# A change to a kernel

A Trainium2 kernel in raw Bass. Each change is traced through the code before it is run; then its result is given, and at the end why.

## The inputs

From the reference program:

~~~python
kernel_name = 'mk_gnn_resnorm_d1_gnn_r8_9e3543'
~~~

The reference program's inputs, by name, type and shape:

~~~text
x: float32 [384, 1024]
src: int32 [6144]
dst: int32 [6144]
edge_type_5: int32 [6144]
L0_gnn_edge_type_weights: float32 [4]
L0_gnn_wq: float32 [1024, 1024]
L0_gnn_bq: float32 [1024]
L0_gnn_wk: float32 [1024, 1024]
L0_gnn_bk: float32 [1024]
L0_gnn_wv: float32 [1024, 1024]
L0_gnn_bv: float32 [1024]
L0_gnn_wiq: float32 [1024, 1024]
L0_gnn_biq: float32 [1024]
L0_gnn_wik: float32 [1024, 1024]
L0_gnn_bik: float32 [1024]
L0_gnn_wiv: float32 [1024, 1024]
L0_gnn_biv: float32 [1024]
L0_gnn_wo: float32 [1024, 1024]
L0_gnn_bo: float32 [1024]
~~~

## The kernel

This version passes the check below. Parts that the changes do not touch are left out, as marked.

~~~python
from contextlib import ExitStack
import concourse.bass as bass
import numpy as np
from concourse import mybir
F32 = mybir.dt.float32
F32R = mybir.dt.float32r
BF16 = mybir.dt.bfloat16
FP16 = mybir.dt.float16
I32 = mybir.dt.int32
ACT = mybir.ActivationFunctionType
ALU = mybir.AluOpType
AX_X = mybir.AxisListType.X
ds = bass.ds
P = 128
N = 384
NT = N // P
F = 1024
KT = F // P
HEADS = 16
D = F // HEADS
PAIRS = HEADS // 2
HALF = 512
ETYPES = 4
LN_EPS = 1e-5
E = 6144
CHUNKS = E // P
GC = 8
GROUPS = CHUNKS // GC
GE = GC * P
PACK = 8
DH = N // PACK
RING = 4
L1_TILES = 3 * KT
IV_TILE = L1_TILES
PAIR_TILE = IV_TILE + KT
WO_TILE = PAIR_TILE + 2 * PAIRS
TILES = WO_TILE + KT
LAST_TILES = TILES - RING
SCORE_PLACES = (1, 3, 4)
LEAD = 2
POOL_COLS = 896
FIRST_COLS = 448
WARM_UP = 22
HALVES = (slice(0, HALF), slice(HALF, F))
V2_PIECES = [[(2 * n + h, HALVES[h]) for h in range(2)] for n in range(NT)]
OUT_PIECES = [[(6, HALVES[0]), (7, HALVES[1])], [(0, HALVES[0]), (1, HALVES[1])],
              [(3, HALVES[0]), (4, slice(HALF, F - HALF // 2)), (2, slice(F - HALF // 2, F))]]
NEG = -3.0e38
SCALE = 1.0 / 8.0
BITS = slice(0, DH)
CODES = slice(DH, 2 * DH)
def gnn_layer(nc, x_t, x_rows, weights, bias_cols, bias_rows, edge_weights, edge_cols, edge_rows,
              key_rows, src_rows, out):
    with ExitStack() as ctx:
        def sb(name, shape, dt):
            return ctx.enter_context(nc.sbuf_tensor(name, shape, dt))
        def sem(name):
            return ctx.enter_context(nc.semaphore(name))
        x_hi, x_lo = sb("x_hi", [P, KT, N], F32R), sb("x_lo", [P, KT, N], F32R)
        att_hi, att_lo = x_hi, x_lo
# ... lines 61 to 63 left out
        pt_hi, pt_lo = h_hi[:, V0 + 4:V0 + 7, :], h_lo[:, V0 + 4:V0 + 7, :]
        w_raw = sb("w_raw", [P, RING, F], F32)
        w_hi, w_lo = sb("w_hi", [P, RING, F], F32R), sb("w_lo", [P, RING, F], F32R)
        v2 = sb("v2", [P, NT, F], F32)
        vp_hi, vp_lo = sb("vp_hi", [P, 2, NT, 3 * D], F32R), sb("vp_lo", [P, 2, NT, 3 * D], F32R)
        probs = sb("probs", [P, 2 * NT, N], F32)
        mask = sb("mask", [P, NT, N], F32)
        ident = sb("ident", [P, P], F32)
        res = sb("res", [P, NT, F], F32)
        row = sb("row", [P, F], F32)
# ... lines 74 to 76 left out
        mean_var = sb("mean_var", [P, NT, 2], F32)
        std = sb("std", [P, NT], F32)
        rstd, shift = sb("rstd", [P, NT], F32), sb("shift", [P, NT], F32)
        v2_flat = v2[:, :, :].rearrange("p a b -> p (a b)")
        h_hi_flat, h_lo_flat = (h[:, :, :].rearrange("p b n -> p (b n)") for h in (h_hi, h_lo))
        def w_part(t, s, cols):
            if isinstance(t, int) and t >= LAST_TILES:
                place = slice((t - LAST_TILES) * F + cols.start, (t - LAST_TILES) * F + cols.stop)
                return h_hi_flat[:, place], h_lo_flat[:, place]
            return w_hi[:, s, cols], w_lo[:, s, cols]
        def x_raw(s):
            return v2_flat[:, 2 * N * s:2 * N * (s + 1)].rearrange("p (k n) -> p k n", k=2)
# ... lines 89 to 107 left out
        iota_i = sb("iota_i", [P, N], I32)
# ... lines 109 to 112 left out
        mov = sb("mov", [P, GC, 2 * DH], BF16)
# ... lines 114 to 120 left out
        tab_i = sb("tab_i", [P, NT, DH], I32)
        ident4 = sb("ident4", [P, P], F32)
        diag = picked.rearrange("p c d -> p (c d)").rearrange("p (t n) -> p t n", t=NT)
        field = probs[:, 0:NT, :].bitcast(I32).rearrange("p t (d r) -> p t d r", r=PACK)
        pick1 = probs[:, 0:NT, :]
        codes = probs[:, NT:2 * NT, :]
        bank = [ctx.enter_context(nc.psum_tensor(f"bank{i}", [P, HALF], F32)) for i in range(8)]
        acc = bank[6:8]
        score_bank = [bank[i] for i in (0, 1, 2, 3, 4, 0)]
        pt_bank = [bank[i] for i in (3, 4, 2)]
        gather_ps = bank[5][:, 0:GC * DH].rearrange("p (c d) -> p c d", c=GC)
        scatter_ps, last_scatter_ps = (b[:, 0:NT * 2 * DH].rearrange("p (t d) -> p t d", t=NT)
                                       for b in (bank[4], acc[1]))
        def v_pair(a):
            return v2[:, :, ds(a * P, P)].rearrange("p n (h d) -> p n h d", h=2)
        def v_split(vp, par):
            return vp[:, par, :, :].rearrange("p n (z d) -> p n z d", z=3)[:, :, 0:3:2, :]
        raw_loaded = [sem(f"raw_loaded{s}") for s in range(RING)]
        x_loaded = [sem(f"x_loaded{s}") for s in range(4)]
        small_loaded = sem("small_loaded")
# ... lines 141 to 149 left out
        acc_free = sem("acc_free")
# ... lines 151 to 156 left out
        soft_a, soft_b, soft_pos = sem("soft_a"), sem("soft_b"), sem("soft_pos")
        mask_built = sem("mask_built")
        v2_acc, v2_ready = sem("v2_acc"), sem("v2_ready")
        vp_hi_done, vp_lo_done = sem("vp_hi_done"), sem("vp_lo_done")
        scores_seen = sem("scores_seen")
        scores_ready, masked, exp_done, probs_ready = (
            sem(n) for n in ("scores_ready", "masked", "exp_done", "probs_ready"))
        pt_ready, pt_hi_done, pt_lo_done, pv_done = (
            sem(n) for n in ("pt_ready", "pt_hi_done", "pt_lo_done", "pv_done"))
        att_hi_done, att_lo_done = sem("att_hi_done"), sem("att_lo_done")
        res_ready = sem("res_ready")
        y_ready, var_ready, std_ready, rstd_ready, left_ready, right_ready = (
            sem(n) for n in ("y_ready", "var_ready", "std_ready", "rstd_ready", "left_ready", "right_ready"))
        stored = sem("stored")
        dve_step = sem("dve_step")
        act_step = sem("act_step")
# ... lines 173 to 175 left out
        def _(sp):
            def first_tile(s):
                sp.dma_start(w_raw[:, s, :], weights[s, :, :]).then_inc(raw_loaded[s], 16)
            def load_tile(t, s):
                sp.wait_ge(w_hi_done, t - RING + 1)
                sp.wait_ge(w_lo_dve, t - RING + 1)
                sp.wait_ge(w_lo_pool, t - RING + 1)
                sp.dma_start(w_raw[:, s, :], weights[ds(t, 1), :, :].rearrange("a p n -> (a p) n"))\
                  .then_inc(raw_loaded[s], 16)
            def load_rows(g, slot):
                sp.dma_start(keyb[:, slot, :], key_rows[ds(g, 1), :].to_broadcast([P, GE]))\
                  .then_inc(rows_loaded, 16)
                sp.dma_start(srcb[:, slot, :], src_rows[ds(g, 1), :].to_broadcast([P, GE]))\
                  .then_inc(rows_loaded, 16)
            first_tile(0)
            for p in range(4):
                sp.dma_start(x_raw(p), x_t[:, 2 * p:2 * p + 2, :]).then_inc(x_loaded[p], 16)
            first_tile(1)
            sp.dma_start(bcol[:, :], bias_cols).then_inc(small_loaded, 16)
            sp.dma_start(ew[:, :], edge_weights.to_broadcast([P, ETYPES])).then_inc(small_loaded, 16)
            sp.wait_ge(edge_prep, 1)
            sp.dma_start(key_rows.rearrange("g (c e) -> (g c) e", e=P), er_key[:, :]).then_inc(scratch_stored, 16)
            sp.dma_start(src_rows.rearrange("g (c e) -> (g c) e", e=P), er_src[:, :]).then_inc(scratch_stored, 16)
            first_tile(2)
            sp.wait_ge(scratch_stored, 32)
            load_rows(0, 0)
            first_tile(3)
            sp.dma_start(row[:, :], bias_rows[0:1, :].to_broadcast([P, F])).then_inc(biv_loaded, 16)
            with sp.Fori(1, GROUPS) as g:
                sp.wait_ge(rows_loaded, 32 * g)
                sp.wait_ge(mov_ready, g)
                load_rows(g, ds(g % 2, 1))
                for s in range(RING):
                    load_tile(4 * g + s, s)
            with sp.Fori(GROUPS, TILES // RING) as g:
                for s in range(RING):
                    load_tile(4 * g + s, s)
            for n in range(NT):
                for h, ready in enumerate((left_ready, right_ready)):
                    half = slice(h * HALF, (h + 1) * HALF)
                    sp.wait_ge(ready, n + 1)
                    sp.dma_start(out[n * P:(n + 1) * P, half], res[:, n, half]).then_inc(stored, 16)
            sp.wait_ge(stored, 16 * 2 * NT)
        @block.gpsimd
        def _(pool):
            nc.gpsimd.iota(iota_i[:, :], pattern=[[1, N]], base=0, channel_multiplier=0).then_inc(consts, 1)
            nc.gpsimd.iota(node_i[:, :], pattern=[[P, NT]], base=0, channel_multiplier=1).then_inc(consts, 1)
            nc.gpsimd.memset(later[:, :], 1.0).then_inc(pool_step, 1)
            nc.gpsimd.memset(ident[:, :], 0.0).then_inc(pool_step, 1)
            pool.wait_ge(pool_step, 2)
            nc.gpsimd.affine_select(out=later[:, :], in_=later[:, :], compare_op=ALU.is_gt, fill=0.0, base=0,
                                    pattern=[[1, GE]], channel_multiplier=-1).then_inc(consts, 1)
            nc.gpsimd.affine_select(out=ident[:, :], in_=ident[:, :], compare_op=ALU.not_equal, fill=1.0, base=0,
                                    pattern=[[1, P]], channel_multiplier=-1).then_inc(consts, 1)
            for t in range(LEAD):
                pool.wait_ge(w_hi_done, t + 1)
                nc.gpsimd.tensor_tensor(w_lo[:, t, 0:FIRST_COLS], w_raw[:, t, 0:FIRST_COLS],
                                        w_hi[:, t, 0:FIRST_COLS].bitcast(F32), ALU.subtract).then_inc(w_lo_pool, 1)
            def low_part(t, s):
                pool.wait_ge(w_hi_done, t + 1)
                hi, lo = w_part(t, s, slice(0, POOL_COLS))
                nc.gpsimd.tensor_tensor(lo, w_raw[:, s, 0:POOL_COLS], hi.bitcast(F32), ALU.subtract)\
                    .then_inc(w_lo_pool, 1)
            def v_low(a, par):
                pool.wait_ge(vp_hi_done, a + 1)
                for n in range(NT):
                    ins = nc.gpsimd.tensor_tensor(v_split(vp_lo, par)[:, n, :, :], v_pair(a)[:, n, :, :],
                                                  v_split(vp_hi, par)[:, n, :, :].bitcast(F32), ALU.subtract)
                ins.then_inc(vp_lo_done, 1)
            with pool.Fori(0, (PAIR_TILE - IV_TILE + L1_TILES) // RING) as g:
                for s in range(RING):
                    low_part(RING * g + (s + LEAD), (s + LEAD) % RING)
            def step(j, par):
                t = PAIR_TILE + 2 * j
                s0 = (2 * par + LEAD) % RING
                if not (isinstance(j, int) and j == 0):
                    v_low(j - 1, 1 - par)
                low_part(t + LEAD, s0)
                low_part(t + LEAD + 1, s0 + 1)
            step(0, 0)
            step(1, 1)
            pool.wait_ge(res_loaded, 16)
            pool.wait_ge(bo_loaded, 16)
            for n in range(NT):
                nc.gpsimd.tensor_tensor(res[:, n, :], res[:, n, :], row[:, :], ALU.add).then_inc(res_ready, 1)
            with pool.Fori(1, PAIRS // 2) as jj:
                step(2 * jj, 0)
                step(2 * jj + 1, 1)
            step(PAIRS, 0)
            for t in range(LAST_TILES, TILES):
                low_part(t, t % RING)
        @block.scalar
        def _(act):
            act.dma_start(er[:, :, :], edge_rows).then_inc(edges_loaded, 16)
            act.dma_start(ec[:, :, :], edge_cols).then_inc(edges_loaded, 16)
            act.wait_ge(consts_dve, 1)
            nc.scalar.activation(std[:, 0:1], ident4[:, 0:1], ACT.Copy)
            def high_part(t, s, raws):
                act.wait_ge(raw_loaded[s], 16 * raws)
                nc.scalar.activation(w_part(t, s, slice(0, F))[0], w_raw[:, s, :], ACT.Copy).then_inc(w_hi_done, 1)
            def split(t, s, raws):
                act.wait_ge(tile_done, t - RING + 1)
                high_part(t, s, raws)
            high_part(0, 0, 1)
            for s in range(4):
                act.wait_ge(x_loaded[s], 16)
                nc.scalar.activation(x_hi[:, 2 * s:2 * s + 2, :], x_raw(s), ACT.Copy).then_inc(x_hi_done, 1)
            high_part(1, 1, 1)
            act.wait_ge(small_loaded, 32)
            act.wait_ge(consts_dve, 2)
            def group(g, first=False):
                for s in range(RING):
                    t = RING * g + s
                    high_part(t + LEAD, (s + LEAD) % RING, g + 1 + (s + LEAD) // RING)
                    act.wait_ge(tile_done, t + 1)
                    nc.scalar.activation(h_hi[:, ds(t, 1), :].rearrange("p a n -> p (a n)"), acc[s % 2][:, 0:N],
                                         ACT.Identity, bias=bcol[:, ds(t, 1)]).then_inc(acc_hi, 1)
# ... lines 293 to 302 left out
                    if s == 3:
                        for c in range(2):
                            act.wait_ge(act_step, 2 * g + 2)
                            part = edge_hot[:, GC // 2 * c:GC // 2 * (c + 1), :]
                            ins = nc.scalar.activation(part, part, ACT.Relu, bias=1.0, scale=-1.0)
# ... lines 308 to 311 left out
            nc.scalar.activation(ew_abs[:, :], ew[:, :], ACT.Abs).then_inc(act_step, 1)
            act.wait_ge(act_step, 2 * GROUPS + 1)
            nc.scalar.activation(ew_exp[:, :], ew_abs[:, :], ACT.Exp, scale=-1.0).then_inc(act_step, 1)
            act.wait_ge(act_step, 2 * GROUPS + 2)
            nc.scalar.activation(ew_ln[:, :], ew_exp[:, :], ACT.Ln, bias=1.0).then_inc(soft_a, 1)
            for t in range(IV_TILE, PAIR_TILE):
                split(t + LEAD, (t + LEAD) % RING, (t + LEAD) // RING + 1)
            def evacuate(t, u, slot, which):
                act.wait_ge(tile_done, t + 1)
                nc.scalar.activation(qk_hi[:, 2 * slot + which, :], acc[which][:, 0:N], ACT.Identity,
                                     bias=bcol[:, ds(u, 1)]).then_inc(acc_hi, 1)
            def att_high(a):
                act.wait_ge(pv_done, 2 * NT * (a + 1))
                nc.scalar.activation(att_hi[:, ds(a, 1), :].rearrange("p a n -> p (a n)"), bank[5][:, 0:N],
                                     ACT.Copy).then_inc(att_hi_done, 1)
            def v_high(a, par):
                nc.scalar.activation(v_split(vp_hi, par), v_pair(a), ACT.Copy).then_inc(vp_hi_done, 1)
            def exps(a, tiles=range(2 * NT)):
                for i in tiles:
                    act.wait_ge(masked, 2 * NT * a + (i + 1))
                    nc.scalar.activation(probs[:, i, :], probs[:, i, :], ACT.Exp, bias=neg_max[:, i:i + 1],
                                         scale=-1.0, accum_out=row_sum[:, i:i + 1]).then_inc(exp_done, 1)
            def pt_high(a, groups):
                for g in groups:
                    act.wait_ge(pt_ready, 2 * NT * a + (g + 1))
                    if g >= NT:
                        act.wait_ge(pv_done, 2 * NT * a + (g - NT + 1))
                    nc.scalar.activation(pt_hi[:, g % 3, :], pt_bank[g % 3][:, 0:N], ACT.Copy)\
                        .then_inc(pt_hi_done, 1)
            def step(j, par, first=0):
                t = PAIR_TILE + 2 * j
                a = j - 1
                s0 = (2 * par + LEAD) % RING
                raws = (t + LEAD) // RING + 1 if isinstance(j, int) else first
                attend = not (isinstance(j, int) and j < 1)
                split(t + LEAD, s0, raws)
                if attend:
                    if isinstance(j, int) and a == 0:
                        act.wait_ge(v2_ready, 2 * NT)
                        act.dma_start(res[:, :, :], x_rows).then_inc(res_loaded, 16)
                        act.dma_start(row[:, :], bias_rows[1:2, :].to_broadcast([P, F])).then_inc(bo_loaded, 16)
                    v_high(a, 1 - par)
                    if not (isinstance(j, int) and j < 2):
                        att_high(a - 1)
                    exps(a)
                evacuate(t, L1_TILES + 2 * j, par, 0)
                if attend:
                    pt_high(a, range(2 * NT - 1))
                evacuate(t + 1, L1_TILES + 1 + 2 * j, par, 1)
                if attend:
                    pt_high(a, range(2 * NT - 1, 2 * NT))
                split(t + LEAD + 1, s0 + 1, raws)
            step(0, 0)
            step(1, 1)
            with act.Fori(1, PAIRS // 2) as jj:
                step(2 * jj, 0, first=jj + (PAIR_TILE + LEAD) // RING + 1)
                step(2 * jj + 1, 1, first=jj + (PAIR_TILE + 2 + LEAD) // RING + 1)
            a = PAIRS - 1
            split(WO_TILE + 2, 2, (WO_TILE + 2) // RING + 1)
            v_high(a, 1)
            att_high(a - 1)
            exps(a, range(0, 3))
            split(WO_TILE + 3, 3, (WO_TILE + 3) // RING + 1)
            exps(a, range(3, 6))
            pt_high(a, (0, 1))
            act.wait_ge(tile_done, WO_TILE)
            for i in range(RING):
                if i == 2:
                    pt_high(a, (4, 5))
                if i == 3:
                    att_high(a)
                high_part(LAST_TILES + i, i, LAST_TILES // RING + 1)
                if i == 0:
                    pt_high(a, (2, 3))
            for n in range(NT):
                act.wait_ge(var_ready, n + 1)
                nc.scalar.activation(std[:, n:n + 1], mean_var[:, n, 1:2], ACT.Sqrt, bias=LN_EPS)\
                    .then_inc(std_ready, 1)
                act.wait_ge(rstd_ready, n + 1)
                right = res[:, n, HALF:F]
                nc.scalar.activation(right, right, ACT.Identity, bias=shift[:, n:n + 1], scale=rstd[:, n:n + 1])\
                    .then_inc(right_ready, 1)
        @block.vector
        def _(dve):
            steps = [0, 0]
            def then_settle(ins):
                steps[1] += 1
                ins.then_inc(dve_step, 1)
                dve.wait_ge(dve_step, steps[0] + steps[1])
            def new_part(before):
                steps[0], steps[1] = before, 0
            nc.vector.memset(ident4[:, :], 0.0).then_inc(consts_dve, 1)
            nc.vector.memset(vp_hi[:, :, :, D:2 * D].bitcast(F32), 0.0)
            nc.vector.memset(vp_lo[:, :, :, D:2 * D].bitcast(F32), 0.0).then_inc(acc_free, 2)
            nc.vector.memset(table[:, :, :], 0.0).then_inc(gathered, 1)
            nc.vector.memset(one_i[:, :], 1).then_inc(mov_ready, 1)
            dve.wait_ge(edges_loaded, 32)
            then_settle(nc.vector.tensor_copy(er_src[:, :], er[:, 0, :]))
            nc.vector.scalar_tensor_tensor(out=er_key[:, :], in0=er[:, 0, :], scalar=float(N), in1=er[:, 1, :],
                                           op0=ALU.mult, op1=ALU.add).then_inc(edge_prep, 1)
            def low_part(t, s, cols=POOL_COLS):
                dve.wait_ge(w_hi_done, t + 1)
                hi, lo = w_part(t, s, slice(cols, F))
                nc.vector.tensor_tensor(lo, w_raw[:, s, cols:F], hi.bitcast(F32), ALU.subtract)\
                    .then_inc(w_lo_dve, 1)
# ... lines 417 to 452 left out
            def count_later(g, slot, chunks):
                for c in chunks:
                    n = GE - P * c
                    dve.wait_ge(dve_step, steps[0] + steps[1] - 2)
                    steps[1] += 1
                    nc.vector.scalar_tensor_tensor(
                        out=unread[:, c % 3, 0:n], in0=keyb[:, slot, P * c:GE].rearrange("p a e -> p (a e)"),
                        scalar=key[:, ds(GC * g + c, 1)], in1=later[:, 0:n],
                        op0=ALU.is_equal, op1=ALU.mult, accum_out=n_later[:, c:c + 1]).then_inc(dve_step, 1)
# ... lines 462 to 483 left out
            def add_to_table(g, sums):
                dve.wait_ge(scattered, g)
                then_settle(nc.vector.tensor_tensor(table[:, :, :], sums, table[:, :, :], ALU.add))
                nc.vector.tensor_copy(table_bits[:, :, :], table[:, :, BITS]).then_inc(table_ready, 1)
            def evacuate(t, s):
                dve.wait_ge(acc_hi, t + 1)
                nc.vector.scalar_tensor_tensor(
                    out=h_lo[:, ds(t, 1), :].rearrange("p a n -> p (a n)"), in0=acc[s % 2][:, 0:N],
                    scalar=bcol[:, ds(t, 1)],
                    in1=h_hi[:, ds(t, 1), :].rearrange("p a n -> p (a n)").bitcast(F32),
                    op0=ALU.add, op1=ALU.subtract).then_inc(acc_free, 1)
# ... lines 495 to 514 left out
            STEPS_PER_GROUP = 6 + GC
# ... lines 516 to 520 left out
            def lows(t):
                low_part(t + LEAD, (t + LEAD) % RING)
# ... lines 523 to 554 left out
            for n in range(NT):
                for h in range(2):
# ... lines 557 to 560 left out
                    nc.vector.tensor_tensor(v2[:, n, h * HALF:(h + 1) * HALF], bank[2 * n + h][:, :],
                                            row[:, h * HALF:(h + 1) * HALF], ALU.add).then_inc(v2_ready, 1)
            def evacuate_pair(u, slot, which):
                dve.wait_ge(acc_hi, u + 1)
                nc.vector.scalar_tensor_tensor(
                    out=qk_lo[:, 2 * slot + which, :], in0=acc[which][:, 0:N], scalar=bcol[:, ds(u, 1)],
                    in1=qk_hi[:, 2 * slot + which, :].bitcast(F32),
                    op0=ALU.add, op1=ALU.subtract).then_inc(acc_free, 1)
            def att_low(a):
                dve.wait_ge(att_hi_done, a + 1)
                nc.vector.tensor_tensor(att_lo[:, ds(a, 1), :].rearrange("p a n -> p (a n)"), bank[5][:, 0:N],
                                        att_hi[:, ds(a, 1), :].rearrange("p a n -> p (a n)").bitcast(F32),
                                        ALU.subtract).then_inc(att_lo_done, 1)
            def mask_scores(a, i):
                dve.wait_ge(scores_ready, 2 * NT * a + (i + 1))
                dve.sem_inc(scores_seen, 1)
                nc.vector.tensor_tensor_reduce(out=probs[:, i, :], in0=score_bank[i][:, 0:N], in1=mask[:, i // 2, :],
                                               scale=-SCALE, scalar=3.0e38, op0=ALU.add, op1=ALU.min,
                                               accum_out=neg_max[:, i:i + 1]).then_inc(masked, 1)
            def normalise(a, tiles):
                dve.wait_ge(exp_done, 2 * NT * a + (tiles[-1] + 1))
                cols = slice(tiles[0], tiles[-1] + 1)
                then_settle(nc.vector.reciprocal(row_inv[:, cols], row_sum[:, cols]))
                for i in tiles:
                    nc.vector.tensor_scalar(probs[:, i, :], probs[:, i, :], row_inv[:, i:i + 1], None,
                                            ALU.mult).then_inc(probs_ready, 1)
            def pt_low(a, groups):
                for g in groups:
                    dve.wait_ge(pt_hi_done, 2 * NT * a + (g + 1))
                    nc.vector.tensor_tensor(pt_lo[:, g % 3, :], pt_bank[g % 3][:, 0:N],
                                            pt_hi[:, g % 3, :].bitcast(F32), ALU.subtract)\
                        .then_inc(pt_lo_done, 1)
            def softmax(a):
                if not (isinstance(a, int) and a == 0):
                    dve.wait_ge(pt_ready, 2 * NT * a)
                mask_scores(a, 0)
                mask_scores(a, 1)
                if not (isinstance(a, int) and a == 0):
                    att_low(a - 1)
                mask_scores(a, 2)
                mask_scores(a, 3)
                normalise(a, (0, 1))
                mask_scores(a, 4)
                mask_scores(a, 5)
                normalise(a, (2, 3))
                normalise(a, (4,))
                normalise(a, (5,))
            def step(j, par):
                t = PAIR_TILE + 2 * j
                a = j - 1
                s0 = (2 * par + LEAD) % RING
                attend = not (isinstance(j, int) and j < 1)
                low_part(t + LEAD, s0)
                if attend:
                    softmax(a)
                evacuate_pair(L1_TILES + 2 * j, par, 0)
                if attend:
                    pt_low(a, range(2 * NT - 1))
                evacuate_pair(L1_TILES + 1 + 2 * j, par, 1)
                if attend:
                    pt_low(a, range(2 * NT - 1, 2 * NT))
                low_part(t + LEAD + 1, s0 + 1)
            SOFTMAX_STEPS = 4
            step(0, 0)
            step(1, 1)
# ... lines 626 to 637 left out
            for i in range(RING):
                if i == 2:
                    pt_low(a, (4, 5))
                if i == 3:
                    att_low(a)
                low_part(LAST_TILES + i, i)
                if i == 0:
                    pt_low(a, (2, 3))
            dve.wait_ge(res_ready, NT)
            for n in range(NT):
                for i, (b, cols) in enumerate(OUT_PIECES[n]):
                    part = res[:, n, cols]
                    dve.wait_ge(y_ready, 2 * n + i + 1)
                    then_settle(nc.vector.tensor_tensor(part, bank[b][:, 0:cols.stop - cols.start], part, ALU.add))
                    ins = nc.vector.bn_stats(stats[:, n, 6 * i:6 * i + 6], part)
                then_settle(ins)
                nc.vector.bn_aggr(mean_var[:, n, :], stats[:, n, 0:6 * i + 6]).then_inc(var_ready, 1)
                dve.wait_ge(std_ready, n + 1)
                then_settle(nc.vector.reciprocal(rstd[:, n:n + 1], std[:, n:n + 1]))
                nc.vector.scalar_tensor_tensor(out=shift[:, n:n + 1], in0=mean_var[:, n, 0:1], scalar=-1.0,
                                               in1=rstd[:, n:n + 1], op0=ALU.mult, op1=ALU.mult)\
                    .then_inc(rstd_ready, 1)
                left = res[:, n, 0:HALF]
                nc.vector.tensor_scalar(left, left, mean_var[:, n, 0:1], rstd[:, n:n + 1],
                                        ALU.subtract, ALU.mult).then_inc(left_ready, 1)
        @block.tensor
        def _(pe):
            def tile_ready(t):
                pe.wait_ge(w_lo_dve, t + 1)
                pe.wait_ge(w_lo_pool, t + 1)
            def by_outputs(out_ps, s, k, moving_hi, moving_lo):
                cols = slice(k * P, (k + 1) * P)
                pe.matmul(out_ps, w_hi[:, s, cols], moving_hi, start=(k == 0), stop=False)
                pe.matmul(out_ps, w_hi[:, s, cols], moving_lo, start=False, stop=False)
                return pe.matmul(out_ps, w_lo[:, s, cols], moving_hi, start=False, stop=(k == KT - 1))
# ... lines 673 to 682 left out
            def gather(g):
                pe.wait_ge(table_ready, g)
                pe.wait_ge(at_ready, g)
                for c in range(GC):
                    for t in range(NT):
                        ins = pe.matmul(gather_ps[:, c, :], node_hot[:, t, c * P:(c + 1) * P], table_bits[:, t, :],
                                        start=(t == 0), stop=(t == NT - 1))
                ins.then_inc(gathered, 1)
            def scatter(g, sums):
                pe.wait_ge(a_ready, g)
                pe.wait_ge(mov_ready, g + 1)
                for t in range(NT):
                    for c in range(GC):
                        ins = pe.matmul(sums[:, t, :], edge_hot[:, c, t * P:(t + 1) * P], mov[:, c, :],
                                        start=(c == 0), stop=(c == GC - 1))
                ins.then_inc(scattered, 1)
# ... lines 699 to 718 left out
            for k in range(KT):
                t = IV_TILE + k
                tile_ready(t)
                if k == 0:
                    pe.wait_ge(acc_free, L1_TILES + 1)
                if k == KT - 1:
                    pe.wait_ge(acc_free, L1_TILES + 2)
                for n in range(NT):
                    if k == 0 and n == 2:
# ... lines 728 to 731 left out
                    if k == KT - 1:
                        last[0].then_inc(v2_acc, 1)
                        if n < NT - 1:
                            last[1].then_inc(v2_acc, 1)
                last[1].then_inc(tile_done, 1)
                if k == 0:
                    pe.wait_ge(acc_free, L1_TILES + 2)
                    scatter(GROUPS, last_scatter_ps)
            pe.wait_ge(table_ready, GROUPS)
            def scores(a, par, b):
                q = slice(b * P, (b + 1) * P)
                if b == 2:
                    pe.wait_ge(masked, 2 * NT * a + 1)
                for n, (left, right) in enumerate(((qk_hi, qk_hi), (qk_hi, qk_lo), (qk_lo, qk_hi))):
                    for h in range(2):
                        i = 2 * b + h
                        rows = slice(h * D, (h + 1) * D)
                        ins = pe.matmul(score_bank[i][:, 0:N], left[rows, 2 * par, q], right[rows, 2 * par + 1, :],
                                        start=(n == 0), stop=(n == 2))
                        if n == 2:
                            ins.then_inc(scores_ready, 1)
            def transposes(a, g):
                h, m = divmod(g, NT)
                pe.wait_ge(probs_ready, 2 * NT * a + (2 * NT - 1 + h))
                for b in range(NT):
                    ins = pe.transpose(pt_bank[g % 3][:, b * P:(b + 1) * P],
                                       probs[:, 2 * b + h, m * P:(m + 1) * P], ident[:, :])
                ins.then_inc(pt_ready, 1)
            def values(a, par, g):
                h, m = divmod(g, NT)
                if g == 0:
                    pe.wait_ge(vp_lo_done, a + 1)
                    if not (isinstance(a, int) and a == 0):
                        pe.wait_ge(att_lo_done, a)
                pe.wait_ge(pt_lo_done, 2 * NT * a + (g + 1))
                cols = slice(h * D, h * D + 2 * D)
                for n, (left, right) in enumerate(((vp_hi, pt_hi), (vp_hi, pt_lo), (vp_lo, pt_hi))):
                    ins = pe.matmul(bank[5][:, 0:N], left[:, par, m, cols], right[:, g % 3, :],
                                    start=(g == 0 and n == 0), stop=(g == 2 * NT - 1 and n == 2))
                ins.then_inc(pv_done, 1)
            def step(j, par):
                start = isinstance(j, int) and j < 1
                more = not (isinstance(j, int) and j < 2)
                a = j - 1
                t = PAIR_TILE + 2 * j
                for which in range(2):
                    tile_ready(t + which)
                    pe.wait_ge(acc_free, L1_TILES + 2 * j + (which + 1))
                    for k in range(KT):
                        ins = by_outputs(acc[which][:, 0:N], 2 * par + which, k, h_hi[:, which * KT + k, :],
                                         h_lo[:, which * KT + k, :])
                        if k == KT - 1:
                            ins.then_inc(tile_done, 1)
                        if start:
                            continue
                        if which == 0:
                            if more and k == 0:
                                values(a - 1, par, 2 * NT - 2)
                            if more and k == 1:
                                values(a - 1, par, 2 * NT - 1)
                            if k == 1:
                                pe.wait_ge(acc_free, L1_TILES + 2 + 2 * j)
                                if isinstance(a, int) and a == 0:
                                    pe.wait_ge(v2_ready, 2 * NT)
                            if k in SCORE_PLACES:
                                scores(a, 1 - par, SCORE_PLACES.index(k))
                        else:
                            if k >= 4:
                                values(a, 1 - par, k - 4)
                            if k >= 2:
                                transposes(a, k - 2)
# ... lines 803 to 807 left out
            def project(n, k, pieces=slice(None)):
                if n == 0:
                    tile_ready(WO_TILE + k)
                    pe.wait_ge(att_lo_done, k + 1)
                cols = slice(n * P, (n + 1) * P)
                return by_nodes(OUT_PIECES[n][pieces], WO_TILE + k, att_hi[:, k, cols], att_lo[:, k, cols],
                                k == 0, k == KT - 1)
            a = PAIRS - 1
            values(a - 1, 0, 2 * NT - 2)
            values(a - 1, 0, 2 * NT - 1)
            pe.wait_ge(acc_free, L1_TILES + 2 + 2 * PAIRS)
            for k in range(NT):
                scores(a, 1, k)
                project(0, k)
            pe.wait_ge(masked, 2 * NT * PAIRS)
            project(1, 0)
            project(1, 1)
# ... lines 825 to 832 left out
            values(a, 1, 4)
            project(1, 5)
            values(a, 1, 5)
            project(2, 0)
            project(2, 1)
            project(2, 2)
            for k in range(6, KT):
                last = project(0, k)
            for ins in last:
                ins.then_inc(y_ready, 1)
            for k in range(6, KT):
                last = project(1, k)
            for ins in last:
                ins.then_inc(y_ready, 1)
            for i in range(len(OUT_PIECES[2])):
                for k in range(3, KT):
                    last = project(2, k, slice(i, i + 1))
                last[0].then_inc(y_ready, 1)
_OUT = (N, F)
def kernel(x, src, dst, edge_type_5, L0_gnn_edge_type_weights, L0_gnn_wq, L0_gnn_bq, L0_gnn_wk, L0_gnn_bk,
# ... lines 853 to 856 left out
    def by_out(w):
        return np.asarray(w).reshape(KT, P, KT, P).transpose(0, 3, 2, 1).reshape(KT, P, F)
    def by_in(w):
        return np.asarray(w).T.reshape(KT, P, F)
# ... lines 861 to 880 left out
    args = [nc.dram_tensor(n, v.shape, mybir.dt.from_np(v.dtype), kind="ExternalInput").ap()
            for n, v in arrays.items()]
    key_rows = nc.dram_tensor("key_rows", (GROUPS, GE), F32, kind="Internal").ap()
    src_rows = nc.dram_tensor("src_rows", (GROUPS, GE), FP16, kind="Internal").ap()
    out = nc.dram_tensor("out", _OUT, F32, kind="ExternalOutput").ap()
# ... lines 886 to 889 left out
~~~

## The check

Each version is built for the chip and then run in the instruction-level simulator with its race detector on. The run must end, and the outputs must be finite and agree with the reference within bounds. A version can fail by a data race, a semaphore race, a deadlock, NaN or inf, wrong values, a read of memory that it has not written, or a refusal by the build. The simulator fills memory that was never written with NaN and refuses most reads of bytes that still belong to an earlier tile.

## Change 1, to the kernel above

~~~diff
--- before.py
+++ after.py
@@ -44,7 +44,7 @@
 HALVES = (slice(0, HALF), slice(HALF, F))
 V2_PIECES = [[(2 * n + h, HALVES[h]) for h in range(2)] for n in range(NT)]
 OUT_PIECES = [[(6, HALVES[0]), (7, HALVES[1])], [(0, HALVES[0]), (1, HALVES[1])],
-              [(3, HALVES[0]), (4, slice(HALF, F - HALF // 2)), (2, slice(F - HALF // 2, F))]]
+              [(2, HALVES[0]), (3, slice(HALF, F - HALF // 2)), (4, slice(F - HALF // 2, F))]]
 NEG = -3.0e38
 SCALE = 1.0 / 8.0
 BITS = slice(0, DH)
@@ -65,7 +65,8 @@
         w_raw = sb("w_raw", [P, RING, F], F32)
         w_hi, w_lo = sb("w_hi", [P, RING, F], F32R), sb("w_lo", [P, RING, F], F32R)
         v2 = sb("v2", [P, NT, F], F32)
-        vp_hi, vp_lo = sb("vp_hi", [P, 2, NT, 3 * D], F32R), sb("vp_lo", [P, 2, NT, 3 * D], F32R)
+        vp = sb("vp", [P, 2, NT, 6 * D], F32R)
+        EVEN_HIGH, EVEN_LOW, ODD_LOW, ODD_HIGH, ZERO, ODD_AGAIN = range(6)
         probs = sb("probs", [P, 2 * NT, N], F32)
         mask = sb("mask", [P, NT, N], F32)
         ident = sb("ident", [P, P], F32)
@@ -121,20 +122,24 @@
         tab_i = sb("tab_i", [P, NT, DH], I32)
         ident4 = sb("ident4", [P, P], F32)
         diag = picked.rearrange("p c d -> p (c d)").rearrange("p (t n) -> p t n", t=NT)
+        att_half = iota_i[:, :].bitcast(F32)
+        att_sum = mov[:, :, :].rearrange("p c d -> p (c d)").bitcast(F32)
         field = probs[:, 0:NT, :].bitcast(I32).rearrange("p t (d r) -> p t d r", r=PACK)
         pick1 = probs[:, 0:NT, :]
         codes = probs[:, NT:2 * NT, :]
         bank = [ctx.enter_context(nc.psum_tensor(f"bank{i}", [P, HALF], F32)) for i in range(8)]
         acc = bank[6:8]
-        score_bank = [bank[i] for i in (0, 1, 2, 3, 4, 0)]
-        pt_bank = [bank[i] for i in (3, 4, 2)]
+        score_bank = [bank[i] for i in (0, 1, 2, 3, 0, 1)]
+        pt_bank = [bank[i] for i in (2, 3)]
+        out_bank = [bank[i] for i in (4, 5)]
         gather_ps = bank[5][:, 0:GC * DH].rearrange("p (c d) -> p c d", c=GC)
         scatter_ps, last_scatter_ps = (b[:, 0:NT * 2 * DH].rearrange("p (t d) -> p t d", t=NT)
                                        for b in (bank[4], acc[1]))
         def v_pair(a):
             return v2[:, :, ds(a * P, P)].rearrange("p n (h d) -> p n h d", h=2)
-        def v_split(vp, par):
-            return vp[:, par, :, :].rearrange("p n (z d) -> p n z d", z=3)[:, :, 0:3:2, :]
+        def v_slots(par, first, last):
+            step = last - first
+            return vp[:, par, :, :].rearrange("p n (z d) -> p n z d", z=6)[:, :, first:last + 1:step, :]
         raw_loaded = [sem(f"raw_loaded{s}") for s in range(RING)]
         x_loaded = [sem(f"x_loaded{s}") for s in range(4)]
         small_loaded = sem("small_loaded")
@@ -157,16 +162,17 @@
         soft_a, soft_b, soft_pos = sem("soft_a"), sem("soft_b"), sem("soft_pos")
         mask_built = sem("mask_built")
         v2_acc, v2_ready = sem("v2_acc"), sem("v2_ready")
-        vp_hi_done, vp_lo_done = sem("vp_hi_done"), sem("vp_lo_done")
+        vp_hi_done, vp_done = sem("vp_hi_done"), sem("vp_done")
         scores_seen = sem("scores_seen")
         scores_ready, masked, exp_done, probs_ready = (
             sem(n) for n in ("scores_ready", "masked", "exp_done", "probs_ready"))
         pt_ready, pt_hi_done, pt_lo_done, pv_done = (
             sem(n) for n in ("pt_ready", "pt_hi_done", "pt_lo_done", "pv_done"))
+        half_done, sum_done = sem("half_done"), sem("sum_done")
         att_hi_done, att_lo_done = sem("att_hi_done"), sem("att_lo_done")
         res_ready = sem("res_ready")
-        y_ready, var_ready, std_ready, rstd_ready, left_ready, right_ready = (
-            sem(n) for n in ("y_ready", "var_ready", "std_ready", "rstd_ready", "left_ready", "right_ready"))
+        y_ready, var_ready, std_ready, rstd_ready, out_act, out_dve = (
+            sem(n) for n in ("y_ready", "var_ready", "std_ready", "rstd_ready", "out_act", "out_dve"))
         stored = sem("stored")
         dve_step = sem("dve_step")
         act_step = sem("act_step")
@@ -211,9 +217,11 @@
                 for s in range(RING):
                     load_tile(4 * g + s, s)
             for n in range(NT):
-                for h, ready in enumerate((left_ready, right_ready)):
-                    half = slice(h * HALF, (h + 1) * HALF)
-                    sp.wait_ge(ready, n + 1)
+                for h, half in enumerate(HALVES):
+                    if n < NT - 1:
+                        sp.wait_ge(out_act, 2 * n + h + 1)
+                    else:
+                        sp.wait_ge((out_dve, out_act)[h], (1, 2 * n + 1)[h])
                     sp.dma_start(out[n * P:(n + 1) * P, half], res[:, n, half]).then_inc(stored, 16)
             sp.wait_ge(stored, 16 * 2 * NT)
         @block.gpsimd
@@ -238,10 +246,17 @@
                     .then_inc(w_lo_pool, 1)
             def v_low(a, par):
                 pool.wait_ge(vp_hi_done, a + 1)
+                highs, lows = v_slots(par, EVEN_HIGH, ODD_HIGH), v_slots(par, EVEN_LOW, ODD_LOW)
                 for n in range(NT):
-                    ins = nc.gpsimd.tensor_tensor(v_split(vp_lo, par)[:, n, :, :], v_pair(a)[:, n, :, :],
-                                                  v_split(vp_hi, par)[:, n, :, :].bitcast(F32), ALU.subtract)
-                ins.then_inc(vp_lo_done, 1)
+                    nc.gpsimd.tensor_tensor(lows[:, n, :, :], v_pair(a)[:, n, :, :],
+                                            highs[:, n, :, :].bitcast(F32), ALU.subtract)
+                nc.gpsimd.tensor_copy(v_slots(par, ODD_AGAIN - 1, ODD_AGAIN)[:, :, 1, :],
+                                      highs[:, :, 1, :].bitcast(F32)).then_inc(vp_done, 1)
+            def att_low(a):
+                pool.wait_ge(att_hi_done, a + 1)
+                nc.gpsimd.tensor_tensor(att_lo[:, ds(a, 1), :].rearrange("p a n -> p (a n)"), att_sum,
+                                        att_hi[:, ds(a, 1), :].rearrange("p a n -> p (a n)").bitcast(F32),
+                                        ALU.subtract).then_inc(att_lo_done, 1)
             with pool.Fori(0, (PAIR_TILE - IV_TILE + L1_TILES) // RING) as g:
                 for s in range(RING):
                     low_part(RING * g + (s + LEAD), (s + LEAD) % RING)
@@ -250,6 +265,8 @@
                 s0 = (2 * par + LEAD) % RING
                 if not (isinstance(j, int) and j == 0):
                     v_low(j - 1, 1 - par)
+                if not (isinstance(j, int) and j < 2):
+                    att_low(j - 2)
                 low_part(t + LEAD, s0)
                 low_part(t + LEAD + 1, s0 + 1)
             step(0, 0)
@@ -262,8 +279,10 @@
                 step(2 * jj, 0)
                 step(2 * jj + 1, 1)
             step(PAIRS, 0)
-            for t in range(LAST_TILES, TILES):
-                low_part(t, t % RING)
+            for i in range(RING):
+                if i == RING - 1:
+                    att_low(PAIRS - 1)
+                low_part(LAST_TILES + i, i)
         @block.scalar
         def _(act):
             act.dma_start(er[:, :, :], edge_rows).then_inc(edges_loaded, 16)
@@ -320,12 +339,17 @@
                 act.wait_ge(tile_done, t + 1)
                 nc.scalar.activation(qk_hi[:, 2 * slot + which, :], acc[which][:, 0:N], ACT.Identity,
                                      bias=bcol[:, ds(u, 1)]).then_inc(acc_hi, 1)
+            def att_half_out(a, h):
+                pe_groups = 2 * NT * a + (NT + NT * h)
+                act.wait_ge(pv_done, pe_groups)
+                here, there = slice(h * D, (h + 1) * D), slice((1 - h) * D, (2 - h) * D)
+                nc.scalar.activation(att_half[here, :], out_bank[h][there, 0:N], ACT.Copy).then_inc(half_done, 1)
             def att_high(a):
-                act.wait_ge(pv_done, 2 * NT * (a + 1))
-                nc.scalar.activation(att_hi[:, ds(a, 1), :].rearrange("p a n -> p (a n)"), bank[5][:, 0:N],
+                act.wait_ge(sum_done, 2 * a + 2)
+                nc.scalar.activation(att_hi[:, ds(a, 1), :].rearrange("p a n -> p (a n)"), att_sum,
                                      ACT.Copy).then_inc(att_hi_done, 1)
             def v_high(a, par):
-                nc.scalar.activation(v_split(vp_hi, par), v_pair(a), ACT.Copy).then_inc(vp_hi_done, 1)
+                nc.scalar.activation(v_slots(par, EVEN_HIGH, ODD_HIGH), v_pair(a), ACT.Copy).then_inc(vp_hi_done, 1)
             def exps(a, tiles=range(2 * NT)):
                 for i in tiles:
                     act.wait_ge(masked, 2 * NT * a + (i + 1))
@@ -336,7 +360,7 @@
                     act.wait_ge(pt_ready, 2 * NT * a + (g + 1))
                     if g >= NT:
                         act.wait_ge(pv_done, 2 * NT * a + (g - NT + 1))
-                    nc.scalar.activation(pt_hi[:, g % 3, :], pt_bank[g % 3][:, 0:N], ACT.Copy)\
+                    nc.scalar.activation(pt_hi[:, g % 3, :], pt_bank[g % 2][:, 0:N], ACT.Copy)\
                         .then_inc(pt_hi_done, 1)
             def step(j, par, first=0):
                 t = PAIR_TILE + 2 * j
@@ -351,15 +375,20 @@
                         act.dma_start(res[:, :, :], x_rows).then_inc(res_loaded, 16)
                         act.dma_start(row[:, :], bias_rows[1:2, :].to_broadcast([P, F])).then_inc(bo_loaded, 16)
                     v_high(a, 1 - par)
-                    if not (isinstance(j, int) and j < 2):
+                    if isinstance(j, int) and j < 2:
+                        exps(a)
+                    else:
+                        att_half_out(a - 1, 1)
+                        exps(a, range(0, 2))
                         att_high(a - 1)
-                    exps(a)
+                        exps(a, range(2, 2 * NT))
                 evacuate(t, L1_TILES + 2 * j, par, 0)
                 if attend:
                     pt_high(a, range(2 * NT - 1))
                 evacuate(t + 1, L1_TILES + 1 + 2 * j, par, 1)
                 if attend:
                     pt_high(a, range(2 * NT - 1, 2 * NT))
+                    att_half_out(a, 0)
                 split(t + LEAD + 1, s0 + 1, raws)
             step(0, 0)
             step(1, 1)
@@ -369,8 +398,10 @@
             a = PAIRS - 1
             split(WO_TILE + 2, 2, (WO_TILE + 2) // RING + 1)
             v_high(a, 1)
+            att_half_out(a - 1, 1)
+            exps(a, range(0, 2))
             att_high(a - 1)
-            exps(a, range(0, 3))
+            exps(a, range(2, 3))
             split(WO_TILE + 3, 3, (WO_TILE + 3) // RING + 1)
             exps(a, range(3, 6))
             pt_high(a, (0, 1))
@@ -378,7 +409,9 @@
             for i in range(RING):
                 if i == 2:
                     pt_high(a, (4, 5))
+                    att_half_out(a, 0)
                 if i == 3:
+                    att_half_out(a, 1)
                     att_high(a)
                 high_part(LAST_TILES + i, i, LAST_TILES // RING + 1)
                 if i == 0:
@@ -388,9 +421,9 @@
                 nc.scalar.activation(std[:, n:n + 1], mean_var[:, n, 1:2], ACT.Sqrt, bias=LN_EPS)\
                     .then_inc(std_ready, 1)
                 act.wait_ge(rstd_ready, n + 1)
-                right = res[:, n, HALF:F]
-                nc.scalar.activation(right, right, ACT.Identity, bias=shift[:, n:n + 1], scale=rstd[:, n:n + 1])\
-                    .then_inc(right_ready, 1)
+                for half in HALVES if n < NT - 1 else HALVES[1:]:
+                    nc.scalar.activation(res[:, n, half], res[:, n, half], ACT.Identity, bias=shift[:, n:n + 1],
+                                         scale=rstd[:, n:n + 1]).then_inc(out_act, 1)
         @block.vector
         def _(dve):
             steps = [0, 0]
@@ -401,8 +434,7 @@
             def new_part(before):
                 steps[0], steps[1] = before, 0
             nc.vector.memset(ident4[:, :], 0.0).then_inc(consts_dve, 1)
-            nc.vector.memset(vp_hi[:, :, :, D:2 * D].bitcast(F32), 0.0)
-            nc.vector.memset(vp_lo[:, :, :, D:2 * D].bitcast(F32), 0.0).then_inc(acc_free, 2)
+            nc.vector.memset(vp[:, :, :, ZERO * D:(ZERO + 1) * D].bitcast(F32), 0.0).then_inc(acc_free, 2)
             nc.vector.memset(table[:, :, :], 0.0).then_inc(gathered, 1)
             nc.vector.memset(one_i[:, :], 1).then_inc(mov_ready, 1)
             dve.wait_ge(edges_loaded, 32)
@@ -566,11 +598,13 @@
                     out=qk_lo[:, 2 * slot + which, :], in0=acc[which][:, 0:N], scalar=bcol[:, ds(u, 1)],
                     in1=qk_hi[:, 2 * slot + which, :].bitcast(F32),
                     op0=ALU.add, op1=ALU.subtract).then_inc(acc_free, 1)
-            def att_low(a):
-                dve.wait_ge(att_hi_done, a + 1)
-                nc.vector.tensor_tensor(att_lo[:, ds(a, 1), :].rearrange("p a n -> p (a n)"), bank[5][:, 0:N],
-                                        att_hi[:, ds(a, 1), :].rearrange("p a n -> p (a n)").bitcast(F32),
-                                        ALU.subtract).then_inc(att_lo_done, 1)
+            def add_halves(a, h):
+                dve.wait_ge(half_done, 2 * a + (h + 1))
+                if h == 0 and not (isinstance(a, int) and a == 0):
+                    dve.wait_ge(att_lo_done, a)
+                here = slice(h * D, (h + 1) * D)
+                nc.vector.tensor_tensor(att_sum[here, :], out_bank[h][here, 0:N], att_half[here, :], ALU.add)\
+                    .then_inc(sum_done, 1)
             def mask_scores(a, i):
                 dve.wait_ge(scores_ready, 2 * NT * a + (i + 1))
                 dve.sem_inc(scores_seen, 1)
@@ -587,7 +621,7 @@
             def pt_low(a, groups):
                 for g in groups:
                     dve.wait_ge(pt_hi_done, 2 * NT * a + (g + 1))
-                    nc.vector.tensor_tensor(pt_lo[:, g % 3, :], pt_bank[g % 3][:, 0:N],
+                    nc.vector.tensor_tensor(pt_lo[:, g % 3, :], pt_bank[g % 2][:, 0:N],
                                             pt_hi[:, g % 3, :].bitcast(F32), ALU.subtract)\
                         .then_inc(pt_lo_done, 1)
             def softmax(a):
@@ -596,7 +630,7 @@
                 mask_scores(a, 0)
                 mask_scores(a, 1)
                 if not (isinstance(a, int) and a == 0):
-                    att_low(a - 1)
+                    add_halves(a - 1, 1)
                 mask_scores(a, 2)
                 mask_scores(a, 3)
                 normalise(a, (0, 1))
@@ -619,6 +653,7 @@
                 evacuate_pair(L1_TILES + 1 + 2 * j, par, 1)
                 if attend:
                     pt_low(a, range(2 * NT - 1, 2 * NT))
+                    add_halves(a, 0)
                 low_part(t + LEAD + 1, s0 + 1)
             SOFTMAX_STEPS = 4
             step(0, 0)
@@ -638,8 +673,9 @@
             for i in range(RING):
                 if i == 2:
                     pt_low(a, (4, 5))
+                    add_halves(a, 0)
                 if i == 3:
-                    att_low(a)
+                    add_halves(a, 1)
                 low_part(LAST_TILES + i, i)
                 if i == 0:
                     pt_low(a, (2, 3))
@@ -657,9 +693,9 @@
                 nc.vector.scalar_tensor_tensor(out=shift[:, n:n + 1], in0=mean_var[:, n, 0:1], scalar=-1.0,
                                                in1=rstd[:, n:n + 1], op0=ALU.mult, op1=ALU.mult)\
                     .then_inc(rstd_ready, 1)
-                left = res[:, n, 0:HALF]
-                nc.vector.tensor_scalar(left, left, mean_var[:, n, 0:1], rstd[:, n:n + 1],
-                                        ALU.subtract, ALU.mult).then_inc(left_ready, 1)
+            left = res[:, n, HALVES[0]]
+            nc.vector.tensor_scalar(left, left, mean_var[:, n, 0:1], rstd[:, n:n + 1],
+                                    ALU.subtract, ALU.mult).then_inc(out_dve, 1)
         @block.tensor
         def _(pe):
             def tile_ready(t):
@@ -741,7 +777,7 @@
             def scores(a, par, b):
                 q = slice(b * P, (b + 1) * P)
                 if b == 2:
-                    pe.wait_ge(masked, 2 * NT * a + 1)
+                    pe.wait_ge(masked, 2 * NT * a + 2)
                 for n, (left, right) in enumerate(((qk_hi, qk_hi), (qk_hi, qk_lo), (qk_lo, qk_hi))):
                     for h in range(2):
                         i = 2 * b + h
@@ -754,20 +790,28 @@
                 h, m = divmod(g, NT)
                 pe.wait_ge(probs_ready, 2 * NT * a + (2 * NT - 1 + h))
                 for b in range(NT):
-                    ins = pe.transpose(pt_bank[g % 3][:, b * P:(b + 1) * P],
+                    ins = pe.transpose(pt_bank[g % 2][:, b * P:(b + 1) * P],
                                        probs[:, 2 * b + h, m * P:(m + 1) * P], ident[:, :])
                 ins.then_inc(pt_ready, 1)
             def values(a, par, g):
                 h, m = divmod(g, NT)
                 if g == 0:
-                    pe.wait_ge(vp_lo_done, a + 1)
-                    if not (isinstance(a, int) and a == 0):
-                        pe.wait_ge(att_lo_done, a)
+                    pe.wait_ge(vp_done, a + 1)
+                if m == 0 and not (isinstance(a, int) and a == 0):
+                    pe.wait_ge(sum_done, 2 * a + (h - 1))
                 pe.wait_ge(pt_lo_done, 2 * NT * a + (g + 1))
-                cols = slice(h * D, h * D + 2 * D)
-                for n, (left, right) in enumerate(((vp_hi, pt_hi), (vp_hi, pt_lo), (vp_lo, pt_hi))):
-                    ins = pe.matmul(bank[5][:, 0:N], left[:, par, m, cols], right[:, g % 3, :],
-                                    start=(g == 0 and n == 0), stop=(g == 2 * NT - 1 and n == 2))
+                def product(slots, pt, start=False, stop=False):
+                    rows = D * len(slots)
+                    return pe.matmul(out_bank[h][0:rows, 0:N], vp[:, par, m, slots.start * D:slots.stop * D],
+                                     pt[:, g % 3, :], start=start, stop=stop)
+                both = range(ODD_LOW, ODD_HIGH + 1) if h else range(EVEN_HIGH, EVEN_LOW + 1)
+                high = range(ZERO, ODD_AGAIN + 1) if h else range(EVEN_HIGH, EVEN_HIGH + 1)
+                if m < NT - 1:
+                    product(both, pt_hi, start=(m == 0))
+                    ins = product(high, pt_lo)
+                else:
+                    product(high, pt_lo)
+                    ins = product(both, pt_hi, stop=True)
                 ins.then_inc(pv_done, 1)
             def step(j, par):
                 start = isinstance(j, int) and j < 1
@@ -833,6 +877,7 @@
             values(a, 1, 4)
             project(1, 5)
             values(a, 1, 5)
+            pe.wait_ge(sum_done, 2 * a + 1)
             project(2, 0)
             project(2, 1)
             project(2, 2)
~~~

### Trace

1. Hunks in order.
- `OUT_PIECES[2]`: banks 3,4,2 become 2,3,4.
- `vp_hi`/`vp_lo` become one `vp` [P,2,NT,384] with six slots of D=64: EVEN_HIGH 0, EVEN_LOW 1, ODD_LOW 2, ODD_HIGH 3, ZERO 4, ODD_AGAIN 5.
- `att_half` aliases `iota_i` (384 fp32); `att_sum` aliases `mov`.
- `score_bank` is 0,1,2,3,0,1; `pt_bank` is 2,3; `out_bank` is 4,5.
- Semaphores: `vp_done`, `half_done`, `sum_done`, `out_act`, `out_dve`.
- SP output waits; Pool `v_low` and `att_low`; ACT `att_half_out`, `att_high`, `pt_high`, final normalisation; DVE zero memset, `add_halves`, `pt_low`, final `left`; PE `scores`, `transposes`, `values`, and a wait before `project(2, 0)`.

2. Space. `vp` holds 2*3*384 fp32 = 9216 bytes per partition; the two old tensors held 2*3*192*4*2 = 9216. `mov` is 8*96 bf16 = 1536 bytes (DH = 48), so `att_sum` is 384 fp32, equal to N. `iota_i` is 384 int32. No growth in SBUF.

3. Slots. `v_slots(par, 0, 3)` slices `0:4:3`, slots 0 and 3. `v_slots(par, 1, 2)` slices `1:3:1`, slots 1 and 2. `v_slots(par, 4, 5)` slices `4:6:1`; index 1 is slot 5. For h=0, `both` is 0..1, columns 0:128, and `high` is slot 0 alone, 64 columns. For h=1, `both` is 2..3 and `high` is 4..5, so zeros go to rows 0:64 and odd high to 64:128. Every slot read is written: 0 and 3 by ACT, 1, 2 and 5 by Pool, 4 by the memset.

4. Is the arithmetic right? For h=0 rows 0:64 get hi*pt_hi + hi*pt_lo, and rows 64:128 get lo*pt_hi. ACT moves `out_bank[0][64:128]` to `att_half[0:64]`; DVE adds rows 0:64. For h=1 rows 0:64 get lo*pt_hi and rows 64:128 get both high products; ACT takes `there` = 0:64 into `here` = 64:128, and DVE adds 64:128. The three products survive, for each head in its own half.

5. Does accumulation start correctly? m=0 starts with `both`, 128 rows, clearing four quadrants. Then `high` for h=0 covers rows 0:64, within covered quadrants. At m=2 the last is `both` with `stop=True`, covering all 128 rows. `start` occurs once per bank. Closed by `product(both, pt_hi, start=(m == 0))`.

6. Operand legality. ACT reads PSUM partitions 64:128 and writes SBUF 0:64; lane shift at quadrant starts. DVE's `add_halves` has one PSUM input and one SBUF input, both starting at `here`; only one PSUM tensor. Pool's `att_low` reads SBUF only. Pool `tensor_copy` writes vp (F32R) from a bitcast F32 source, as the subtract does with its output. F32R matmul with a 64-column stationary operand was absent before, though the old kernel had 128. The moving count is 384 and even. The Trainium skill gives no F32R rule against 64 columns.

7. `pt_bank` reuse at two deep. `transposes(a, g)` writes bank 2+(g%2). Group g must follow the reads of g-2 by ACT and DVE. In `step` which=1: k=2 T0, k=3 T1; k=4 `values(0)` then T2; k=5 V1, T3; k=6 V2, T4; k=7 V3, T5. `values(a, par, g)` waits `pt_lo_done >= 6a+g+1`. V0 precedes T2 on PE, and `pt_low(0)` follows `pt_hi_done`, so both readers of group 0 are done. T5 follows V3. Next step does V4 at k=0 and V5 at k=1, before scores at k=1. Scores block 1 writes banks 2 and 3, last used by groups 4 and 5; V4 and V5 have waited. At k=1 V5 precedes `scores` in text. Closed.

8. T0 and T1 against score readers. Scores banks 2,3 are i=2,3, and T0 waits `probs_ready >= 6a+5`. `normalise` order is (0,1), (2,3), (4,), (5,), so five increments follow all `mask_scores`. The banks are clear. `transposes` h=1 waits 6a+6. Fine.

9. Score banks 0 and 1 second use. b=2 writes banks 0 and 1, needing i=0 and i=1 masked. The wait is now `masked >= 6a+2`. `mask_scores` runs in order. Block 0 of the next pair writes banks 0,1, last read by i=4,5 of the pair before; T0 of the pair waited past these. For a=0, `v2_ready >= 6` covers banks 0 to 5 held by V2 pieces.

10. `out_bank` 4 and 5. First write V0 for a=0 is in step 1 which=1, after `v2_ready >= 6`. Bank 4 also held `scatter_ps`; the last scatter uses `acc[1]`, and the earlier reads lie before V2. Within a pair: V0..V2 fill bank 4, V3..V5 bank 5. V0 for a waits `sum_done >= 2a-1`: order of increments is (0,0),(0,1),(1,0)... so 2a-1 means add_halves(a-1,0) finished, which follows ACT's half. V3 waits `sum_done >= 2a`: add_halves(a-1,1) done. Closed.

11. `pv_done` in `att_half_out`: `6a + 3 + 3h`, so h=0 at V2 and h=1 at V5. PE must reach these without depending on ACT later. In step j, `att_half_out(a, 0)` comes after `pt_high(a, 5)`. pt_high(5) waits `pv_done >= 6a+3`, the same value. h=1 waits 6a+6, V5, which needs pt_lo(5) from the prior step's DVE, before it. In ACT step j the order is `split`, `v_high(a)`, `att_half_out(a-1,1)`, two exps, `att_high`. V5 is at PE which=0, k=1, preceded by `tile_ready(t)` only and `acc_free`. Step t's tile was split in the previous step. The `split(t+LEAD)` waits `tile_done >= t-1`, the previous step. No circle.

12. DVE in step j: `softmax(a)` opens with `pt_ready >= 6a`, masks 0 and 1, then `add_halves(a-1,1)`, waiting `half_done >= 2a`. ACT gives that before any exp of a. `exps(0,1)` wait `masked` 1,2, both ahead. `att_high(a-1)` waits `sum_done >= 2a`, supplied. `exps(2..)` wait masks 2.. after it. `normalise((0,1))` waits exp 2. No circle.

13. `att_sum` hazards. `add_halves(a,0)` overwrites rows 0:64; `att_lo_done >= a` means Pool's att_low(a-1) finished reading, and that followed att_high. `add_halves(a,1)` is later on the same queue, so covered. `att_half` rows 0:64 written by ACT for (a,0): the earlier reader is add_halves(a-1,0). ACT has since waited `sum_done` in att_high(a-1), 2a. Rows 64:128 for (a-1,1): previous reader add_halves(a-2,1), covered by att_high(a-2). Closed.

14. First writes over the aliases. `mov`'s last PE reader is `scatter(GROUPS)`; `table_ready` then `v2_ready` follow on DVE before add_halves. `iota_i` readers sit in the edge phase (partly hidden); mask construction precedes the first scores, and att_half is written after `pv_done >= 3`, downstream of DVE `masked`. Pool does not read iota after its making, as printed.

15. Pool `att_low(j-2)` in step j comes before `low_part(t+LEAD)`. It needs `att_hi_done >= j-1`, from ACT's step j after scores started in PE step j. PE step j which=0 needs tile t's low parts: Pool made `t` and `t+1` in step j-1. Good. DVE low_part(t+LEAD) does not need Pool. ACT's `split(t+LEAD)` precedes. `v_low(j-1)` needs v_high, earlier on ACT. `add_halves(a,0)` on DVE step j waits `att_lo_done >= a` = j-1, i.e. Pool att_low(j-2), done in step j. No circle.

16. `v_high(a, 1-par)` overwrites slots of parity used by a-2; the last reader is V5(a-2), in PE step j-1 at k=1. ACT waits `att_half_out(a-2,1)` in step j-1 on `pv_done >= 6(a-1)`. Pool is ordered through `vp_hi_done`. Slot 5 as well.

17. Is `vp_done` enough for V0? The subtracts carry no increment; the last copy does. Pool writes one partition range per core; the old code signalled only from the last of three subtracts in the same manner. The skill's GPSIMD page says each core runs its own share in order. PE also reads slots 0 and 3: ACT's write completes before Pool's wait. ZERO is covered by `acc_free` 2.

18. The tail. Pool: step(PAIRS,0) does v_low(7), att_low(6), tiles WO_TILE+2, +3; WO_TILE+2 needs no later event. Then low_part for i=0,1,2, and att_low(7) before i=3. ACT: `att_half_out(7,0)` at i=2, `att_half_out(7,1)` and `att_high(7)` at i=3, then high_part(i=3). DVE i=2: pt_low(4,5), add_halves(7,0), low_part; i=3: add_halves(7,1), low_part. att_half_out(7,1) waits pv_done 48 = V5. PE runs V4, project(1,5), V5; these need weights up to WO_TILE+5 (LAST_TILES+1) and pt_low(5). project(0,5) precedes, hidden. att_high(7) awaits add_halves(7,1), whose predecessor low_part(i=2) needs high_part(i=2), issued before. Closed.

19. Output banks in the tail. `project(0)` uses 6,7; `project(1,0)` uses 0,1 after `masked >= 48`. `project(2, 0)` now writes 2,3,4. Banks 2,3 held groups 4,5: V5 waited pt_lo 48, so readers are done. Bank 4 quarter: out_bank[0] must have been read by add_halves(7,0), the fifteenth `sum_done`: `2*7+1` = 15. add_halves(7,0) needs ACT at i=2 after pt_high(4,5), and att_lo_done 7, from step(PAIRS). PE waits after V5, so no circle. Hidden lines use values(a,1,0..3) and transposes in unseen order; with two pt banks, T2 must follow V0, T3 V1, T4 V2 and T5 V3. ACT's `pt_high(2,3)` falls after high_part(4 tiles start) and `tile_done >= WO_TILE`. The tail order is left out, so this stays unverified; V4 and project(1,5) after is consistent with the interleaving.

20. Final normalisation. ACT for n=0,1 does both halves, `out_act` 1..4; for n=2 only right, 5. SP waits 2n+h+1 = 1..4, then `out_dve` 1, and out_act 5. DVE's `left` sits after the loop using n=2, with `rstd` settled and `mean_var` proved by `std_ready`. ACT reads left after `rstd_ready`, and DVE's `part` writes were settled; bn_stats reads are finished before bn_aggr, whose predecessor is settled. Correct.

21. Weighing. No fault found on the printed lines. The riskiest new access is the two-deep `pt_bank` in the left-out tail, followed by `project(2, 0)` onto bank 4, which `pe.wait_ge(sum_done, 2 * a + 1)` closes. In the steps, `values` before `transposes` closes the reuse. The forecast is a pass, with the hidden tail order and the 64-column F32R product as residual risk.

Verdict before the run: it passes the check (chance of passing: 77 in 100).

### Result

The version passed the check.

## Why change 1 passed

A near version failed with a data race:

~~~text
PsumBankConflict: PSUM bank conflict (core 0): PE WRITE(bank1) and the earlier DVE READ(bank1) both use PSUM bank 1, partitions 0-31, and nothing orders them: the earlier instruction is DVE instruction #249 and engine PE is only synchronized with DVE instructions through #248.
[cut]
~~~

From that version to this one:

~~~diff
--- before.py
+++ after.py
@@ -778,5 +778,5 @@
                 q = slice(b * P, (b + 1) * P)
                 if b == 2:
-                    pe.wait_ge(masked, 2 * NT * a + 1)
+                    pe.wait_ge(masked, 2 * NT * a + 2)
                 for n, (left, right) in enumerate(((qk_hi, qk_hi), (qk_hi, qk_lo), (qk_lo, qk_hi))):
                     for h in range(2):
~~~

The riskiest place is the second use of the score banks. `score_bank = [bank[i] for i in (0, 1, 2, 3, 0, 1)]` sends scores 4 and 5 into banks 0 and 1, which `mask_scores` reads for scores 0 and 1. `masked` rises once per `mask_scores`, in DVE order, so `pe.wait_ge(masked, 2 * NT * a + 2)` holds block `b == 2` until both reads are over.

The near version waits for `2 * NT * a + 1`, which proves the read of bank 0 alone. Score 5 then writes bank 1 with nothing behind it. The message says this: PE's write of bank1 against DVE #249's read, with PE synchronized only through #248. It names neither line; #249 is likely `mask_scores` for `i = 1`. The only line that differs is this wait.

The older kernel needed only +1: its list was (0, 1, 2, 3, 4, 0), so just bank 0 was reused.

The rule comes from the message and agrees with the Trainium skill's PSUM page: two engines must be ordered per bank and quadrant, and a pair that meets there at the same time raises a hardware error. The near version on a chip: not run.

The trace in hindsight. The forecast was right. Step 9 decided it: it gives `masked >= 6a+2` and the two reads it covers. The near run confirms that the second count matters.

Step 8 is false in "five increments follow all `mask_scores`": `normalise(a, (0, 1))` stands before `mask_scores(a, 4)`, so only increments 3 to 6 follow all six; the fifth, which T0 awaits, still does.

Step 11 is false in "preceded by `tile_ready(t)` only and `acc_free`": `values` for group 4, with its own `pt_lo_done` wait, also precedes; no circle results.

Step 21 ranks the two-deep `pt_bank` as riskiest; the near run shows the score banks break on one count.

Steps 14, 18 and 19 rested partly on left-out lines. The pass settles, for the simulator, the hidden tail order and the 64-column product.

To carry over. When a list of PSUM banks is shortened so that more banks are written twice, recount the semaphore wait before the second use: it must cover the last earlier reader of every reused bank, not just the first.
